# A change to a kernel

A Trainium2 kernel in raw Bass. Each change is traced through the code before it is run; then its result is given, and at the end why.

## The inputs

From the reference program:

~~~python
kernel_name = 'mk_xattn_seq_d4_seqx_r8_4ece1c'
~~~

The reference program's inputs, by name, type and shape:

~~~text
x: float32 [4, 256, 160]
ctx_768: float32 [4, 512, 96]
L0_xattn_Wq: float32 [160, 160]
L0_xattn_Wk: float32 [96, 160]
L0_xattn_Wv: float32 [96, 160]
L0_xattn_Wo: float32 [160, 160]
L0_xattn_bo: float32 [160]
L1_xattn_n1_g: float32 [160]
L1_xattn_n1_b: float32 [160]
L1_xattn_q1: float32 [160, 160]
L1_xattn_k1: float32 [160, 160]
L1_xattn_v1: float32 [160, 160]
L1_xattn_o1_w: float32 [160, 160]
L1_xattn_o1_b: float32 [160]
L1_xattn_n2_g: float32 [160]
L1_xattn_n2_b: float32 [160]
L1_xattn_q2: float32 [160, 160]
L1_xattn_k2: float32 [96, 160]
L1_xattn_v2: float32 [96, 160]
L1_xattn_o2_w: float32 [160, 160]
L1_xattn_o2_b: float32 [160]
L1_xattn_n3_g: float32 [160]
L1_xattn_n3_b: float32 [160]
L1_xattn_ff_w1: float32 [160, 1280]
L1_xattn_ff_b1: float32 [1280]
L1_xattn_ff_w2: float32 [640, 160]
L1_xattn_ff_b2: float32 [160]
L2_xattn_Wq: float32 [160, 160]
L2_xattn_Wk: float32 [96, 160]
L2_xattn_Wv: float32 [96, 160]
L2_xattn_Wq_ca: float32 [4, 160]
L2_xattn_Wk_ca: float32 [96, 160]
L2_xattn_Wv_ca: float32 [96, 160]
L2_xattn_Wout: float32 [160, 160]
L2_xattn_b_out: float32 [160]
L3_xattn_n1_g: float32 [160]
L3_xattn_n1_b: float32 [160]
L3_xattn_q1: float32 [160, 160]
L3_xattn_k1: float32 [160, 160]
L3_xattn_v1: float32 [160, 160]
L3_xattn_o1_w: float32 [160, 160]
L3_xattn_o1_b: float32 [160]
L3_xattn_n2_g: float32 [160]
L3_xattn_n2_b: float32 [160]
L3_xattn_q2: float32 [160, 160]
L3_xattn_k2: float32 [96, 160]
L3_xattn_v2: float32 [96, 160]
L3_xattn_o2_w: float32 [160, 160]
L3_xattn_o2_b: float32 [160]
L3_xattn_n3_g: float32 [160]
L3_xattn_n3_b: float32 [160]
L3_xattn_ff_w1: float32 [160, 1280]
L3_xattn_ff_b1: float32 [1280]
L3_xattn_ff_w2: float32 [640, 160]
L3_xattn_ff_b2: float32 [160]
~~~

## The kernel

This version passes the check below. Parts that the changes do not touch are left out, as marked.

~~~python
from contextlib import ExitStack
import numpy as np
import concourse.bass as bass
from concourse import mybir
F32 = mybir.dt.float32
FR = mybir.dt.float32r
ALU = mybir.AluOpType
ACT = mybir.ActivationFunctionType
AX = mybir.AxisListType
B, SQ, D = 4, 256, 160
SK, C = 512, 96
P = 128
TQ = SQ // P
DH = D // 2
FF = 4 * D
# ... lines 16 to 19 left out
PAIRS = B // 2
ATT = {
    0: dict(kind="cross", H=20, dh=8, sr=32, nq=SQ, nk=SK, hps=2, hpm=1),
# ... lines 23 to 34 stand in the diff
N_CONST = 8
# ... lines 36 to 46 stand in the diff
W_MAIN = {"q0": (0, 160), "o0": (160, 320), "q3": (320, 480), "o3": (480, 640)}
W_BLOCK = {"qkv": (0, 480), "o1": (480, 640), "q2": (640, 800), "o2": (800, 960), "w1": (960, 2240)}
W_CTX = {0: (0, 320), 3: (320, 640), "ca": (640, 960)}
BIAS = {0: 0, 1: 1, 2: 2, "ff1": 3, 3: 4, 5: 5, 6: 6, "ff3": 7}
# ... lines 51 to 56 stand in the diff
    out, j = [], 0
    for i, s in enumerate(one):
# ... lines 59 to 63 left out
def background(ph, b):
    def ctx_keys(u):
        s = []
        for pair in range(2):
# ... lines 68 to 79 stand in the diff
        if (tag, b) == LAST_FEED:
            return ([("ln", tag, b), ("x_bias", tag, b), ("norm", tag, b), ("h_tr", tag, b)]
                    + [(kind, tag, b, i) for i in range(3) for kind in ("ff_g", "ff_a")] + [("ff_o", tag, b)])
        return ([("ln", tag, b), ("x_bias", tag, b), ("norm", tag, b), ("h_tr", tag, b)] + [("ff_g", tag, b, i) for i in range(3)] + [("gelu", tag, b)]
                + [("ff_a", tag, b, i) for i in range(3)] + [("ff_o", tag, b)])
    if ph == -1:
        return [[[("ctx_tr", b)] + ctx_keys(0), [("x_bias", 0, b), ("h_tr", 0, b)] + queries(0)]]
    if ph == 0:
        return [[output(0) + [("ln", 1, b), ("x_bias", 1, b), ("norm", 1, b), ("h_tr", 1, b)] + own_keys(1)]]
# ... lines 89 to 95 stand in the diff
    if ph == 4:
        return [[output(5) + [("ln", 6, b), ("x_bias", 6, b), ("norm", 6, b), ("h_tr", 6, b)] + queries(6), ctx_keys(6)]]
    last = [output(6) + feed("ff3") + [("store", b)]]
# ... lines 99 to 104 left out
def plan():
    quads, slots, span = [], [], {}
    for r in range(PAIRS):
        for ph, us in enumerate(PHASES):
            for b in (2 * r, 2 * r + 1):
                first = len(slots)
                for u in us:
                    a = ATT[u]
                    n_c = -(-a["nk"] // P)
# ... lines 114 to 126 stand in the diff
        due[step] = (s, rank, len(due))
    for q in quads:
        n, s0 = q["n"], q["start"]
        w = FIRST_W if q["first"] else len(quads[n - 1]["slots"])
# ... lines 131 to 144 stand in the diff
    for r in range(PAIRS):
        for ph in range(len(PHASES)):
            for b in (2 * r, 2 * r + 1):
                if ph + 1 < len(PHASES):
                    hi = span[ph + 1, b][0]
                else:
                    hi = span[0, b + 2][0] if r + 1 < PAIRS else total + TAIL
                if PHASES[ph] == (4, 3):
                    q = [q for q in quads if q["b"] == b and q["u"] == 4][-1]
                    windows.append((q["slots"][-1] + PV_LAG + 1, span[ph, b][1] + C_SPAN, [[last_rows(b)]], ("oev", q["n"])))
                windows.append((span[ph, b][1] + PV_LAG + 1, hi, background(ph, b),
# ... lines 156 to 162 stand in the diff
        b = parts[0][0][0][1 if parts[0][0][0][0] == "ctx_tr" else 2]
# ... lines 164 to 166 left out
    order = simulate(quads, slots, due, stages)
    return order, quads, slots
def takes_buffer(step):
    kind = step[0]
    if kind in ("kv_proj", "qkv_proj", "k_tr", "x_keys"):
        u, b = (4, step[1]) if kind == "x_keys" else step[1:3]
        last = kind == "k_tr" and step[4] == (1 if ATT[u]["sr"] == 64 else 2)
        return "ks", (u, b, step[3] // 2 if kind == "kv_proj" else step[3] if kind == "k_tr" else 0), last
    if kind in ("ff_g", "gelu", "ff_a", "ff_o"):
        return "gate", step[2], kind == "ff_o"
# ... lines 177 to 184 stand in the diff
    kind = step[0]
# ... lines 186 to 216 stand in the diff
        if step[1] == 4 and kind == "q_tr":
# ... lines 218 to 223 left out
    if kind in ("ff_g", "ff_a"):
        n = min(2, FC - 2 * step[3])
        return n * f32(2 * SQ), (act if kind == "ff_g" else dve)(*n * [SQ])
    return {
        "ctx_tr": (4 * TR, act(32, 512)), "kv_proj": (f32(320), act(320, 160)),
# ... lines 229 to 235 stand in the diff
        "store": (0, []),
    }[kind]
LINK = 60
# ... lines 239 to 286 stand in the diff
            u, b, pr = step[1:4]
# ... lines 288 to 295 stand in the diff
            return [("o_nat", step[1], step[2], i) for i in range(1 if step[1] == 3 else 3)]
# ... lines 297 to 301 left out
        if kind in ("ln", "x_bias"):
# ... lines 303 to 307 left out
        if kind in ("ff_g", "ff_a"):
# ... lines 309 to 315 left out
        chain = {"c_tr": ("o_nat", 4, step[1], 0), "c_q": ("c_tr", step[1]), "c_s": ("c_q", step[1]),
                 "c_norm": ("c_s", step[1]),
# ... lines 318 to 323 stand in the diff
    heads = [list(x) for x in streams]
    while any(heads) or any(stages) or any(map(any, active)) or any(active_low):
# ... lines 326 to 329 left out
        for li in heads + active[0] + active[1] + active_low:
# ... lines 331 to 340 left out
            if step[0] in SPARE and len(uses) >= N_SP:
                if uses[-N_SP] not in done:
                    continue
# ... lines 344 to 350 stand in the diff
        li.pop(0)
# ... lines 352 to 354 left out
            held[lock[0]] = None if lock[2] else lock[1]
# ... lines 356 to 365 stand in the diff
        elif step[0] in SPARE:
# ... lines 367 to 369 left out
    return order
# ... lines 371 to 380 stand in the diff
             6: ("o_proj", 5), "ff3": ("o_proj", 6)}
# ... lines 382 to 387 left out
def build(nc, io):
    order, quads, slots = plan()
# ... lines 390 to 396 stand in the diff
                seen[name] = seen.get(name, 0) + 1
                value[name, step] = seen[name]
        if step[0] in SPARE:
# ... lines 400 to 403 left out
    with ExitStack() as ctx:
        def sb(name, shape, dt=F32):
            return ctx.enter_context(nc.sbuf_tensor(name, shape, dt))
        def sem(name):
            return ctx.enter_context(nc.semaphore(name))
# ... lines 409 to 422 left out
        identr = sb("identr", [P, P], FR)
# ... lines 424 to 427 left out
        def two(name, shape, dt=F32):
            return PAIRS * [sb(f"{name}{i}", shape, dt) for i in range(2)]
# ... lines 430 to 434 left out
        natc = sb("natc", [C, D])
# ... lines 436 to 442 stand in the diff
        qs8 = two("qs8", [P, TQ + 1, 8, 64], FR)
        qT = two("qT", [P, 5, SQ], FR)
        qTc = two("qTc", [P, 4, C], FR)
        mx = two("mx", [P, TQ + 1, 20])
        oT = two("oT", [P, 5, SQ])
        oTc = two("oTc", [P, 2, C])
        kbd = two("kbd", [DH, 2, 32])
# ... lines 450 to 456 stand in the diff
        mv = two("mv", [P, TQ, 2])
# ... lines 458 to 461 left out
        cs = sb("cs", [C, 32])
        cmax = sb("cmax", [C, 8])
        cpT = sb("cpT", [32, SQ])
# ... lines 465 to 471 stand in the diff
        s_ca = [sem(f"last_rows_in{b}") for b in range(B)]
        s_blk = [sem(f"block_weights{i}") for i in range(2 * PAIRS)]
        s_used = sem("probs_used")
        dve_link = sem("dve_link")
        act_link = sem("act_link")
        pool_link = sem("pool_link")
        s_out = sem("stored")
# ... lines 479 to 507 stand in the diff
        def query_stack(u, b):
            return qs20[b] if ATT[u]["sr"] == 32 else qs8[b]
        def block_in(eng, u, b):
            eng.wait_ge(s_blk[2 * (b // 2) + (0 if u in (1, 2) else 1)], 48)
        def wts(name, lo=0, hi=None):
# ... lines 513 to 518 left out
        with nc.Block() as block:
            @block.sync
            def _(sp):
# ... lines 522 to 525 left out
                for dst, src in ((wm, "w_main"), (lncols, "lncols"), (kmask, "kmask")):
                    sp.dma_start(dst[:, :, :], io[src]).then_inc(s_w, 16)
                for dst, src in ((cols, "cols"), (wqca, "w_qca"), (spread, "spread"), (vmask, "vmask")):
                    sp.dma_start(dst[:, :], io[src]).then_inc(s_w, 16)
                sp.dma_start(bias[:, :], io["bias"].broadcast_to([P, 8 * D])).then_inc(s_w, 16)
            @block.scalar
            def _(act):
                act.wait_ge(s_ident, 16)
                nc.scalar.activation(identr[:, :], ident[:, :], ACT.Copy).then_inc(s_setup, 1)
# ... lines 535 to 541 stand in the diff
                nc.vector.memset(v8[0][:, :, :, 20:21], 1.0)
# ... lines 543 to 556 left out
        with nc.Block() as block:
            @block.sync
            def _(sp):
                def block_weights(k):
                    sp.dma_start(wb[:, :, :], io["w_blk"][k % 2]).then_inc(s_blk[k], 16)
                    for dst, src in ((wd, "w_down"), (wbc, "w_blkc")):
                        sp.dma_start(dst[:, :], io[src][k % 2]).then_inc(s_blk[k], 16)
                def last_rows_in(b):
                    sp.dma_start(ca_n[b][:, :], io["ctx"][b][NENC:SK, :]).then_inc(s_ca[b], 16)
# ... lines 566 to 568 left out
                for b in range(2):
# ... lines 570 to 589 stand in the diff
                    elif step[0] == "ff_o" and step[2] % 2 == 1 and step != ("ff_o", "ff3", B - 1):
                        taken(sp, step)
                        block_weights(2 * (step[2] // 2) + (1 if step[1] == "ff1" else 2))
                    elif step[0] == "store":
                        b = step[1]
                        taken(sp, ("ff_o", "ff3", b))
                        sp.dma_start(io["out"][b].rearrange("(t r) d -> r t d", r=P), x[b][:, :, :]).then_inc(s_out, 16)
# ... lines 597 to 601 left out
            def _(pe):
# ... lines 603 to 610 left out
                for step in order:
                    kind = step[0]
                    if kind == "st":
                        s = step[1]
                        sl = slots[s]
# ... lines 616 to 629 stand in the diff
                        u, b = quads[n]["u"], quads[n]["b"]
# ... lines 631 to 647 stand in the diff
                        u, b, qd = quads[n]["u"], quads[n]["b"], quads[n]["qd"]
# ... lines 649 to 682 stand in the diff
                    elif kind == "ctx_tr":
                        b = step[1]
                        bank, full = take(step)
# ... lines 686 to 758 left out
                    elif kind == "ca_q":
# ... lines 760 to 762 left out
                        pe.matmul(bank[0:C, 0:D], ca_n[b][:, :], wqca[:, :], start=True, stop=True).then_inc(full, 1)
                    elif kind == "q_tr":
                        _, u, b, gg = step
                        bank, full = take(step)
                        if ATT[u]["kind"] == "self":
                            for t in range(TQ):
# ... lines 769 to 776 stand in the diff
                            for i, (t, rows) in enumerate(q_tiles(u)):
                                mm = pe.matmul(bank[:, k * nq + i * P:k * nq + i * P + rows],
                                               query_stack(u, b)[0:rows, t, g * of(u):(g + 1) * of(u), :].rearrange("p h s -> p (h s)"),
                                               identr[0:rows, 0:rows], start=True, stop=True)
                        mm.then_inc(full, 1)
# ... lines 782 to 875 left out
            def _(act):
# ... lines 877 to 881 left out
                for step in order:
# ... lines 883 to 929 left out
                    elif kind == "k_tr":
                        _, u, b, pr, gg = step
                        bank, free = filled(act, step)
                        ng = ATT[u]["H"] // of(u)
# ... lines 934 to 940 stand in the diff
# ... lines 941 to 964 left out
                    elif kind == "q_proj":
# ... lines 966 to 968 left out
                        split_high(query_stack(u, b), 0, TQ, P, dh, "q", bank[:, 0:TQ * D]).then_inc(S["q_high"], 1)
                    elif kind == "ca_q":
                        b = step[1]
                        bank, free = filled(act, step)
                        split_high(qs8[b], TQ, TQ + 1, C, 20, "q", bank[0:C, 0:D]).then_inc(S["q_high"], 1)
                    elif kind == "q_tr":
# ... lines 975 to 981 stand in the diff
                        nc.scalar.activation(dst, bank[:, 0:w], ACT.Copy).then_inc(free, 1)
# ... lines 983 to 999 left out
            def _(dve):
                links = [0]
                def link(ins):
                    links[0] += 1
                    ins.then_inc(dve_link, 1)
                    dve.wait_ge(dve_link, links[0])
# ... lines 1006 to 1010 left out
                def step_low(step):
# ... lines 1012 to 1030 left out
                    ins.then_inc(done, 1)
                for step in order:
                    kind = step[0]
                    if kind == "max":
                        _, n, i = step
                        u, b = quads[n]["u"], quads[n]["b"]
                        a = ATT[u]
# ... lines 1038 to 1067 stand in the diff
                        b = step[1]
                        dve.wait_ge(S["k_high"], value["k_high", step])
                        split_low(ks8, 0, TQ, P, 20, "k", x[b][:, :, :].rearrange("p t d -> p (t d)")).then_inc(S["x_split"], 1)
# ... lines 1071 to 1084 left out
                    elif kind == "o_nat":
# ... lines 1086 to 1101 left out
                        else:
                            for t in range(TQ):
                                ins = nc.vector.tensor_tensor(nat[b][:, t, P:D].rearrange("p (h d) -> p h d", d=dh),
# ... lines 1105 to 1112 left out
                    elif kind == "ff_a":
# ... lines 1114 to 1119 left out
                        for k, m in enumerate(range(2 * i, min(2 * i + 2, FC))):
                            c = (0 if tag == "ff1" else 2 * FC) + m
                            ins = nc.vector.scalar_tensor_tensor(out=gate[:, m, :], in0=bank[:, k * SQ:(k + 1) * SQ],
# ... lines 1123 to 1156 left out
            def _(pool):
                links = 6
                for step in order:
                    kind = step[0]
                    if kind == "ln":
                        b = step[2]
                        pool.wait_ge(S["var_ready"], value["var_ready", step])
                        links += 1
# ... lines 1165 to 1174 stand in the diff
                            taken(pool, (*ROWS_FROM[tag], b))
                        else:
# ... lines 1177 to 1179 left out
                            if b >= 2:
                                taken(pool, ("ff_o", "ff3", b - 2))
# ... lines 1182 to 1197 stand in the diff
    w = {k: np.asarray(v) for k, v in inputs.items()}
# ... lines 1199 to 1234 left out
~~~

## The check

Each version is built for the chip and then run in the instruction-level simulator with its race detector on. The run must end, and the outputs must be finite and agree with the reference within bounds. A version can fail by a data race, a semaphore race, a deadlock, NaN or inf, wrong values, a read of memory that it has not written, or a refusal by the build. The simulator fills memory that was never written with NaN and refuses most reads of bytes that still belong to an earlier tile.

## Change 1, to the kernel above

~~~diff
--- before.py
+++ after.py
@@ -23,12 +23,11 @@
     1: dict(kind="self", H=20, dh=8, sr=32, nq=SQ, nk=SQ, hps=2, hpm=2),
     2: dict(kind="cross", H=20, dh=8, sr=32, nq=SQ, nk=SK, hps=2, hpm=1),
     3: dict(kind="enc", H=8, dh=20, sr=64, nq=SQ, nk=NENC, hps=2, hpm=1),
-    4: dict(kind="ca", H=8, dh=20, sr=64, nq=C, nk=SQ, hps=4, hpm=2),
+    4: dict(kind="ca", H=8, dh=20, sr=64, nq=C, nk=SQ, hps=2, hpm=2),
     5: dict(kind="self", H=20, dh=8, sr=32, nq=SQ, nk=SQ, hps=2, hpm=2),
     6: dict(kind="cross", H=20, dh=8, sr=32, nq=SQ, nk=SK, hps=2, hpm=1),
 }
 PHASES = [(0,), (1,), (2,), (4, 3), (5,), (6,)]
-MTR_DUE = 0
 WARM_UP = 8
 LAST_FEED = ("ff3", B - 1)
 C_SPAN = 0
@@ -36,11 +35,11 @@
 N_ST = 2
 N_SP = 3
 N_MX = 2
-N_P = 6
-RING = 4
+N_P = 10
+RUN = 2
 PV_LAG = 2
 FIRST_W = 3
-K_LEAD = 4
+Q_LEAD = 4
 TAIL = 40
 BG_LEAD = 11
 M_LEAD = 8
@@ -51,6 +50,20 @@
 LNS = {1: 0, 2: 1, "ff1": 2, 5: 3, 6: 4, "ff3": 5}
 def chunk_rows(nk, c):
     return min(P, nk - P * c)
+def of(u):
+    return P // ATT[u]["sr"]
+def half(u, h):
+    return h % of(u) // (of(u) // 2)
+def same_half(u, qd):
+    hs = range(4 * qd, 4 * qd + 4)
+    return [[h for h in hs if half(u, h) == k] for k in range(2)]
+def runs(u):
+    n_c = -(-ATT[u]["nk"] // P)
+    return [list(range(c, min(c + RUN, n_c))) for c in range(0, n_c, RUN)]
+def items_of(u, qd):
+    a, tiles = ATT[u], q_tiles(u)
+    per = [[(t, rows, hs[i:i + a["hpm"]]) for i in range(0, 2, a["hpm"]) for t, rows in tiles] for hs in same_half(u, qd)]
+    return [item for both in zip(per[1], per[0]) for item in both]
 def q_tiles(u):
     return [(t, P) for t in range(TQ)] if ATT[u]["nq"] == SQ else [(TQ, ATT[u]["nq"])]
 def merge(one, other):
@@ -68,12 +81,16 @@
             s += [("kv_proj", u, b, t) for t in (2 * pair, 2 * pair + 1)]
             s += [("k_tr", u, b, pair, gg) for gg in range(3 if ATT[u]["sr"] == 32 else 2)]
         return s
+    def query_rows(u, n):
+        if ATT[u]["sr"] == 64:
+            return [("q_tr", u, b, gg) for gg in range(n)]
+        return [(kind, u, b, gg) for gg in range(n) for kind in ("q_tr", "qdma")]
     def queries(u):
         n = 3 if ATT[u]["sr"] == 32 else 2
-        return [("m_zero", u, b), ("q_proj", u, b)] + [("q_tr", u, b, gg) for gg in range(n)]
+        return [("q_proj", u, b)] + query_rows(u, n)
     def own_keys(u):
-        return ([("m_zero", u, b)] + [("qkv_proj", u, b, t) for t in range(TQ)] + [("k_tr", u, b, 0, gg) for gg in range(3)]
-                + [("q_tr", u, b, gg) for gg in range(3)])
+        return ([("qkv_proj", u, b, t) for t in range(TQ)] + [("k_tr", u, b, 0, gg) for gg in range(3)]
+                + query_rows(u, 3))
     def output(u):
         return [("o_nat", u, b, i) for i in range(3)] + [("o_tr", u, b), ("o_proj", u, b)]
     def feed(tag):
@@ -89,7 +106,7 @@
     if ph == 1:
         return [[output(1) + [("ln", 2, b), ("x_bias", 2, b), ("norm", 2, b), ("h_tr", 2, b)] + queries(2), ctx_keys(2)]]
     if ph == 2:
-        return [[output(2) + feed("ff1"), [("m_zero", 4, b), ("ca_q", b), ("q_tr", 4, b, 0)] + ctx_keys(3) + [("ca_kv", b)]],
+        return [[output(2) + feed("ff1"), [("ca_q", b), ("q_tr", 4, b, 0)] + ctx_keys(3) + [("ca_kv", b)]],
                 [[("x_keys", b), ("k_tr", 4, b, 0, 0), ("k_tr", 4, b, 0, 1)], [("x_bias", 3, b), ("h_tr", 3, b)] + queries(3)]]
     if ph == 3:
         return [[[("o_nat", 3, b, 0), ("o_tr", 3, b), ("c_o", b), ("o_proj", 3, b), ("ln", 5, b), ("x_bias", 5, b), ("norm", 5, b), ("h_tr", 5, b)] + own_keys(5)]]
@@ -114,13 +131,11 @@
                     for qd in range(a["H"] // 4):
                         n, start = len(quads), len(slots)
                         for c in range(n_c):
-                            for h in range(4 * qd, 4 * qd + 4, a["hps"]):
-                                slots.append(dict(n=n, u=u, b=b, c=c, heads=list(range(h, h + a["hps"])),
-                                                  last=c == n_c - 1 and h + a["hps"] == 4 * qd + 4))
+                            for k, heads in enumerate(same_half(u, qd)):
+                                slots.append(dict(n=n, u=u, b=b, c=c, heads=heads, last=c == n_c - 1 and k == 1))
                         quads.append(dict(n=n, b=b, u=u, qd=qd, start=start, n_c=n_c, first=start == first,
                                           slots=list(range(start, len(slots))),
-                                          items=[(t, rows, list(range(h, h + a["hpm"])))
-                                                 for h in range(4 * qd, 4 * qd + 4, a["hpm"]) for t, rows in q_tiles(u)]))
+                                          items=items_of(u, qd)))
                 span[ph, b] = (first, len(slots))
     due = {}
     def put(s, rank, step):
@@ -131,14 +146,14 @@
         hi = s0 - M_LEAD
         lo = hi - w
         m = len(q["items"])
-        put(lo - K_LEAD, 0, ("kdma", n))
         for i in range(m):
             put(lo + (i * w) // m, 1, ("max", n, i))
         put(hi, 2, ("negm", n))
-        put(hi + MTR_DUE, 3, ("mtr", n))
-        for c in range(q["n_c"]):
-            last = max(s for s in q["slots"] if slots[s]["c"] == c)
-            put(last + PV_LAG, 2, ("pv", n, c))
+        put(hi, 3, ("mtr", n))
+        put(hi, 4, ("mdma", n))
+        for i, cs in enumerate(runs(q["u"])):
+            last = max(s for s in q["slots"] if slots[s]["c"] == cs[-1])
+            put(last + PV_LAG, 2, ("pv", n, i))
         put(q["slots"][-1] + PV_LAG, 3, ("oev", n))
     total = len(slots)
     windows = [(-80, 0, background(-1, 0), None), (0, span[0, 1][0], background(-1, 1), None)]
@@ -156,7 +171,7 @@
                                 ("oev", [q["n"] for q in quads if q["b"] == b and q["u"] in PHASES[ph]][-1])))
     stages = [[], []]
     for lo, hi, parts, after in windows:
-        hi -= M_LEAD + FIRST_W + K_LEAD + 1
+        hi -= M_LEAD + FIRST_W + Q_LEAD + 1
         steps = [s for lists in parts for s in spread_lists(lists)]
         for i, s in enumerate(steps):
             put(lo - BG_LEAD + (i * max(hi - lo, 1)) / len(steps), 4, s)
@@ -177,8 +192,6 @@
     if kind in ("c_tr", "c_q", "c_s", "c_norm", "c_p", "c_o") or kind == "o_nat" and step[1] == 4:
         return "c", step[2 if kind == "o_nat" else 1], kind == "c_o"
     return None
-def dirty(quads, n):
-    return n >= RING and ATT[quads[n]["u"]]["sr"] == 32 and ATT[quads[n - RING]["u"]]["sr"] == 64
 def spread_lists(lists):
     return merge(*lists) if len(lists) == 2 else lists[0]
 def cost(step, quads):
@@ -186,31 +199,29 @@
     act = lambda *ns: [("act", sum(60 + 0.834 * n for n in ns))]
     dve = lambda *ns: [("dve", sum(60 + 1.05 * n for n in ns))]
     f32 = lambda n: 1.67 * n
-    if kind in ("kdma", "max", "negm", "mtr", "pv", "oev"):
+    if kind in ("max", "negm", "mtr", "mdma", "pv", "oev"):
         q = quads[step[1]]
         u = q["u"]
         a = ATT[u]
-        dh, nq, nk, groups = a["dh"], a["nq"], a["nk"], 4 * a["sr"] // P
+        nq, nk = a["nq"], a["nk"]
     elif kind in ("kv_proj", "k_tr", "q_tr", "q_proj", "qkv_proj", "o_nat") and len(step) > 2:
         a = ATT[step[1]]
         n_g = a["H"] * a["sr"] // P
-    if kind == "kdma":
-        return 0, [("dma", 2600)]
-    if kind == "clear":
-        return 0, [("pool", 2400)]
+    if kind in ("qdma", "mdma"):
+        return 0, [("dma", 400)]
     if kind == "low":
         return 0, dve(*{"kv_proj": [160], "qkv_proj": [160, 160], "q_proj": [320], "ca_q": [160]}[step[1][0]])
     if kind == "max":
         rows = a["hpm"] * nk
-        return 4 + 0.417 * rows, [("dve", 60 + 1.05 * rows)]
+        return 4 + 0.45 * rows, [("dve", 60 + 1.05 * rows)]
     if kind == "negm":
         return 0, [("dve", 280)]
     if kind == "mtr":
-        return TR * groups * len(q_tiles(u)), dve(groups * nq)
+        return TR, dve(P)
     if kind == "st":
-        return 218, act(512)
+        return 236, act(512)
     if kind == "pv":
-        return 4 * nq * 0.47, []
+        return len(runs(u)[step[2]]) * nq * 1.57, []
     if kind == "oev":
         return 0, act(nq)
     if kind in ("k_tr", "q_tr"):
@@ -229,7 +240,7 @@
         "q_proj": (f32(640), act(640)), "qkv_proj": (f32(960), act(320, 320, 160)),
         "h_tr": (4 * TR, act(256, 256)), "o_tr": (4 * TR, act(256, 256)),
         "o_proj": (f32(640), dve(320)), "ln": (0, [("dve", 760), ("pool", 910)]), "norm": (0, dve(200, 200)),
-        "x_bias": (0, [("pool", 821)]), "m_zero": (0, [("pool", 340)]), "x_keys": (0, act(640, 320) + dve(320)),
+        "x_bias": (0, [("pool", 821)]), "x_keys": (0, act(640, 320) + dve(320)),
         "gelu": (0, [("act", 3700)]), "ff_o": (f32(10 * D), dve(320)), "ca_q": (f32(160), act(320)),
         "ca_kv": (350, dve(32, 32, 160)), "c_tr": (2 * TR, act(96, 96)), "c_q": (f32(4 * 96), act(96, 96)),
         "c_s": (f32(64), dve(32, 32) + act(32)), "c_norm": (0, dve(32, 8, 32)), "c_p": (f32(256), act(256)), "c_o": (f32(512), dve(256, 256)),
@@ -239,48 +250,41 @@
 TR = 109
 HANDOFF = 210
 DMA_LATENCY = 2000
+MODE = 95
 def simulate(quads, slots, due, stages):
-    streams = [[("st", s) for s in range(len(slots))], [], [], [], []]
+    streams = [[("st", s) for s in range(len(slots))], [], [], []]
     for q in quads:
         n = q["n"]
-        streams[1] += [("kdma", n)] + [("max", n, i) for i in range(len(q["items"]))] + [("negm", n)]
-        streams[2].append(("mtr", n))
-        if dirty(quads, n):
-            streams[4].append(("clear", n))
-        streams[3] += [("pv", n, c) for c in range(q["n_c"])] + [("oev", n)]
-    last_of, produced = {}, {}
-    for step in due:
-        if step[0] in ("k_tr", "q_tr"):
-            last_of[step[:3]] = step
+        streams[1] += [("max", n, i) for i in range(len(q["items"]))] + [("negm", n)]
+        streams[2] += [("mtr", n), ("mdma", n)]
+        streams[3] += [("pv", n, i) for i in range(len(runs(q["u"])))] + [("oev", n)]
     pv_of = {}
     for q in quads:
-        for c in range(q["n_c"]):
+        for i, cs in enumerate(runs(q["u"])):
             for s in q["slots"]:
-                if slots[s]["c"] == c:
-                    pv_of[s] = ("pv", q["n"], c)
+                if slots[s]["c"] in cs:
+                    pv_of[s] = ("pv", q["n"], i)
     def needs(step):
         kind = step[0]
-        if kind == "kdma":
-            q = quads[step[1]]
-            return ([last_of["k_tr", q["u"], q["b"]]] + ([("st", quads[q["n"] - RING]["slots"][-1])] if q["n"] >= RING else [])
-                    + ([("clear", q["n"])] if dirty(quads, q["n"]) else []))
-        if kind == "clear":
-            return [("st", quads[step[1] - RING]["slots"][-1])]
+        if kind == "qdma":
+            return [("q_tr", *step[1:])]
         if kind == "max":
-            q = quads[step[1]]
-            return [last_of["q_tr", q["u"], q["b"]], ("kdma", q["n"])]
+            return operands(quads[step[1]])
         if kind == "negm":
-            return [("max", step[1], len(quads[step[1]]["items"]) - 1)]
+            return [("max", step[1], len(quads[step[1]]["items"]) - 1)] + ([("mtr", step[1] - 2)] if step[1] >= 2 else [])
         if kind == "mtr":
-            return [("negm", step[1])]
+            return [("negm", step[1])] + ([("mdma", step[1] - 2)] if step[1] >= 2 else [])
+        if kind == "mdma":
+            return [("mtr", step[1])]
         if kind == "st":
             s = step[1]
-            return [("mtr", slots[s]["n"])] + ([("st", s - N_ST)] if s >= N_ST else []) + ([pv_of[s - N_P]] if s >= N_P else [])
+            return [("mdma", slots[s]["n"])] + ([("st", s - N_ST)] if s >= N_ST else []) + ([pv_of[s - N_P]] if s >= N_P else [])
         if kind == "pv":
-            return ([("st", max(s for s in quads[step[1]]["slots"] if slots[s]["c"] == step[2]))]
+            cs = runs(quads[step[1]]["u"])[step[2]]
+            return ([("st", max(s for s in quads[step[1]]["slots"] if slots[s]["c"] == cs[-1]))]
                     + ([("oev", step[1] - 1)] if step[1] and step[2] == 0 else []))
         if kind == "oev":
-            return [("pv", step[1], quads[step[1]]["n_c"] - 1)]
+            return [("pv", step[1], len(runs(quads[step[1]]["u"])) - 1)]
         if kind == "kv_proj":
             return [("ctx_tr", step[2])]
         if kind == "k_tr":
@@ -288,8 +292,7 @@
             return [("x_keys", b)] if u == 4 else [("low", ("qkv_proj", u, b, 1))] if ATT[u]["kind"] == "self" else [("low", ("kv_proj", u, b, 2 * pr + 1))]
         if kind == "q_tr":
             u, b = step[1:3]
-            return [("low", ("ca_q", b) if u == 4 else ("qkv_proj", u, b, 1) if ATT[u]["kind"] == "self" else ("q_proj", u, b)),
-                    ("m_zero", u, b)]
+            return [("low", ("ca_q", b) if u == 4 else ("qkv_proj", u, b, 1) if ATT[u]["kind"] == "self" else ("q_proj", u, b))]
         if kind in ("q_proj", "qkv_proj"):
             return [("h_tr", step[1], step[2])]
         if kind == "o_tr":
@@ -318,6 +321,19 @@
                  "c_p": ("c_norm", step[1]), "c_o": ("c_p", step[1]), "store": ("ff_o", "ff3", step[1])}
         return [chain[kind]] if kind in chain else []
     clock = dict(pe=0, act=0, dve=0, pool=0, dma=0)
+    mode, lanes = "full", [0, 0]
+    def lane(step):
+        if step[0] == "st":
+            return half(slots[step[1]]["u"], slots[step[1]]["heads"][0])
+        if step[0] == "max":
+            return half(quads[step[1]]["u"], quads[step[1]]["items"][step[2]][2][0])
+        return None
+    def shape(step):
+        return "rows" if step[0] in ("st", "max") else "columns" if step[0] in ("pv", "mtr") else "full"
+    def pe_free(step):
+        if shape(step) != mode:
+            return max(lanes) + MODE
+        return max(clock["pe"], max(lanes) if mode != "rows" else lanes[lane(step)])
     done, order, uses, maxes = {}, [], [], []
     active, active_low = [[], []], []
     held = {}
@@ -344,7 +360,7 @@
                 start = max(start, done[uses[-N_SP]])
             if step[0] == "max" and len(maxes) >= N_MX:
                 start = max(start, done[maxes[-N_MX]])
-            key = (max(start, clock["pe"]), due.get(step)) if cost(step, quads)[0] else (max(start, clock["pe"]), (-10**6, 0, 0))
+            key = (max(start, pe_free(step)), due.get(step)) if cost(step, quads)[0] else (max(start, clock["pe"]), (-10**6, 0, 0))
             if best is None or key < best[0]:
                 best = (key, start, li, step)
         key, start, li, step = best
@@ -356,10 +372,15 @@
         pe, after = cost(step, quads)
         t = start
         if pe:
-            t = clock["pe"] = max(start, clock["pe"]) + pe
+            begin = max(start, pe_free(step))
+            mode, t = shape(step), begin + pe
+            if mode == "rows":
+                lanes[lane(step)], clock["pe"] = t, begin + (pe / 2 if step[0] == "st" else 0)
+            else:
+                lanes, clock["pe"] = [t, t], t
         for eng, ns in after:
             t = clock[eng] = max(t + HANDOFF, clock[eng]) + ns
-        done[step] = t + (DMA_LATENCY if step[0] == "kdma" else HANDOFF)
+        done[step] = t + (DMA_LATENCY if step[0] in ("qdma", "mdma") else HANDOFF)
         if step[0] in LOW:
             uses.append(("low", step))
             active_low.append([("low", step)])
@@ -371,10 +392,16 @@
 SPARE = {"ctx_tr", "kv_proj", "k_tr", "q_proj", "q_tr", "qkv_proj", "o_nat", "o_tr", "o_proj", "h_tr", "ff_g", "ff_a",
          "ff_o", "ca_q", "ca_kv", "c_tr", "c_q", "c_s", "c_p", "c_o", "mtr"}
 LOW = {"kv_proj", "qkv_proj", "q_proj", "ca_q"}
+def operands(q):
+    u, b, qd = q["u"], q["b"], q["qd"]
+    gg = qd // 2 if ATT[u]["sr"] == 32 else qd
+    pairs = 2 if ATT[u]["nk"] > SQ else 1
+    query = ("q_tr", 4, b, 0) if u == 4 else ("qdma" if ATT[u]["sr"] == 32 else "q_tr", u, b, gg)
+    return [("k_tr", u, b, pr, gg) for pr in range(pairs)] + [query]
 SIGNALS = {
     "scores_full": {"st"}, "probs_ready": {"st"}, "max_full": {"max"}, "max_taken": {"max"}, "negm_ready": {"negm"},
     "out_full": {"pv_last"}, "out_taken": {"oev"}, "k_high": {"kv_proj", "x_keys", "qkv_proj"}, "x_split": {"x_keys"},
-    "q_high": {"q_proj", "ca_q"}, "m_zeroed": {"m_zero"}, "cleared": {"clear"}, "x_biased": {"x_bias"}, "var_ready": {"ln"},
+    "q_high": {"q_proj", "ca_q"}, "x_biased": {"x_bias"}, "var_ready": {"ln"},
     "rstd_ready": {"ln"}, "xn_ready": {"norm"}, "gate_ready": {"gelu"}, "c_exp": {"c_s"}, "c_probs": {"c_norm"},
 }
 ROWS_FROM = {1: ("o_proj", 0), 2: ("o_proj", 1), "ff1": ("o_proj", 2), 3: ("ff_o", "ff1"), 5: ("o_proj", 3),
@@ -390,7 +417,7 @@
     value, seen, turn, uses = {}, {}, {}, 0
     for step in order:
         kinds = {step[0]}
-        if step[0] == "pv" and step[2] == -(-ATT[quads[step[1]]["u"]]["nk"] // P) - 1:
+        if step[0] == "pv" and step[2] == len(runs(quads[step[1]]["u"])) - 1:
             kinds.add("pv_last")
         for name, by in SIGNALS.items():
             if kinds & by:
@@ -436,7 +463,8 @@
         hT = two("hT", [DH, 2, SQ])
         ctxT = two("ctxT", [C, SK])
         caT8 = two("caT8", [C, 32])
-        kdense = two("kdense", [P, 5, SK])
+        kdense = two("kdense", [P, 5, SK], FR)
+        kca = two("kca", [P, 2, SQ], FR)
         v20 = two("v20", [P, 4, 20, 9])
         v8 = two("v8", [P, 6, 8, 21])
         qs20 = two("qs20", [P, TQ, 20, 32], FR)
@@ -450,7 +478,9 @@
         vbd = two("vbd", [32, D])
         ks20 = sb("ks20", [P, 2, 20, 32], FR)
         ks8 = sb("ks8", [P, 2, 8, 64], FR)
-        ring = sb("ring", [P, RING, 4, SK], FR)
+        qpad = two("qpad", [P, 2, 5, SQ], FR)
+        mn = [sb(f"mn{i}", [P, TQ, 8], FR) for i in range(2)]
+        mT = [sb(f"mT{i}", [8 * TQ, P], FR) for i in range(2)]
         probs = sb("probs", [P, N_P, 512])
         gate = sb("gate", [P, FC, SQ])
         stats = two("stats", [P, TQ, 6])
@@ -465,7 +495,8 @@
         S = {name: sem(name) for name in SIGNALS}
         spare_full = [sem(f"spare_full{i}") for i in range(N_SP)]
         spare_taken = [sem(f"spare_taken{i}") for i in range(N_SP)]
-        ring_in = [sem(f"ring_in{i}") for i in range(RING)]
+        qpad_in = [[sem(f"padded_queries_in{i}_{gg}") for gg in range(3)] for i in range(2)]
+        m_in = [sem(f"max_rows_in{i}") for i in range(2)]
         s_in = [sem(f"inputs_in{b}") for b in range(B)]
         s_x = [sem(f"rows_in{b}") for b in range(B)]
         s_ident, s_wc = sem("ident_in"), sem("context_weights_in")
@@ -479,29 +510,43 @@
         s_w = sem("weights_in")
         s_setup = sem("setup_done")
         s_warm = sem("zeros_ready")
-        def of(u):
-            return P // ATT[u]["sr"]
-        def region(u, h):
-            return h % 4 if of(u) == 4 else 2 * (h % 2) + h % 4 // 2
-        def key_op(n, h):
-            return ring[:, n % RING, region(quads[n]["u"], h), :]
-        ring_dmas = {n: 4 * (n // RING + 1) for n in range(len(quads))}
+        def side(u, h):
+            k = half(u, h)
+            return slice(64 * k, 64 * k + 64)
+        def key_op(u, b, h):
+            g = h // of(u)
+            if u == 4:
+                return (kca[b][:, g, :] if g < 2 else kdense[b][:, 4, (g - 2) * SQ:(g - 1) * SQ])[side(u, h), :]
+            return kdense[b][side(u, h), g, :]
+        def query_op(u, b, h):
+            g = h // of(u)
+            if ATT[u]["sr"] == 32:
+                return qpad[b][side(u, h), h % 2, g, :]
+            return (qTc if u == 4 else qT)[b][side(u, h), g, :]
+        def query_dst(u, b):
+            return qTc[b] if ATT[u]["kind"] == "ca" else qT[b]
+        def classes(u):
+            return of(u)
+        padded, n_dma = {}, {}
+        for step in order:
+            if step[0] == "qdma":
+                k = (step[2] % 2, step[3])
+                n_dma[k] = n_dma.get(k, 0) + 4
+                padded[step] = 16 * n_dma[k]
+        m_landed, n_dma = {}, [0, 0]
+        for q in quads:
+            n_dma[q["n"] % 2] += classes(q["u"]) * len(q_tiles(q["u"]))
+            m_landed[q["n"]] = 16 * n_dma[q["n"] % 2]
         used_after, count = {}, 0
         for step in order:
             if step[0] == "pv":
                 for s in quads[step[1]]["slots"]:
-                    if slots[s]["c"] == step[2]:
+                    if slots[s]["c"] in runs(quads[step[1]]["u"])[step[2]]:
                         if slots[s]["last"]:
                             used_after[s] = (S["out_full"], step[1] + 1)
                         else:
                             count += 1
                             used_after[s] = (s_used, count)
-        def query_op(u, b):
-            return qTc[b] if ATT[u]["kind"] == "ca" else qT[b]
-        def dense_keys(u, b, g):
-            if u == 4:
-                return oT[b][:, 2 + g, :] if g < 2 else kdense[b][:, 4, (g - 2) * SQ:(g - 1) * SQ]
-            return kdense[b][:, g, :]
         def taken(eng, step):
             b, k = turn[step]
             eng.wait_ge(spare_taken[b], k + 1)
@@ -535,7 +580,8 @@
             @block.vector
             def _(dve):
                 nc.vector.memset(probs[:, 0, :], 0.0).then_inc(s_warm, 1)
-                nc.vector.memset(ring[:, :, :, :].bitcast(F32), 0.0)
+                nc.vector.memset(qpad[0][:, :, :, :].bitcast(F32), 0.0)
+                nc.vector.memset(qpad[1][:, :, :, :].bitcast(F32), 0.0)
                 nc.vector.memset(pv_ps[:, :], 0.0)
                 nc.vector.memset(v20[0][:, :, :, 8:9], 1.0)
                 nc.vector.memset(v20[1][:, :, :, 8:9], 1.0)
@@ -570,20 +616,28 @@
                     last_rows_in(b)
                 block_weights(0)
                 for step in order:
-                    if step[0] == "kdma":
+                    if step[0] == "qdma":
+                        _, u, b, gg = step
+                        g0, g1 = 2 * gg, min(2 * gg + 2, 5)
+                        taken(sp, ("q_tr", u, b, gg))
+                        for j in range(4):
+                            rows = slice(32 * j, 32 * j + 32)
+                            sp.dma_start(qpad[b][rows, j % 2, g0:g1, :].bitcast(F32),
+                                         qT[b][rows, g0:g1, :].bitcast(F32)).then_inc(qpad_in[b % 2][gg], 16)
+                    elif step[0] == "mdma":
                         n = step[1]
                         u, b, qd = quads[n]["u"], quads[n]["b"], quads[n]["qd"]
-                        a = ATT[u]
-                        taken(sp, [s for s in order if s[0] == "k_tr" and s[1] == u and s[2] == b][-1])
-                        if n >= RING:
-                            sp.wait_ge(S["scores_full"], quads[n - RING]["slots"][-1] + 1)
-                        if dirty(quads, n):
-                            sp.wait_ge(S["cleared"], value["cleared", ("clear", n)])
-                        for h in range(4 * qd, 4 * qd + 4):
-                            j, g = h % of(u), h // of(u)
-                            rows = slice(a["sr"] * j, a["sr"] * (j + 1))
-                            sp.dma_start(ring[rows, n % RING, region(u, h), 0:a["nk"]].bitcast(F32),
-                                         dense_keys(u, b, g)[rows, 0:a["nk"]]).then_inc(ring_in[n % RING], 16)
+                        k, sr, dh = classes(u), ATT[u]["sr"], ATT[u]["dh"]
+                        taken(sp, ("mtr", n))
+                        for i, (t, rows) in enumerate(q_tiles(u)):
+                            for j in range(k):
+                                src = mT[n % 2][8 * i + j:8 * i + 8:k, 0:rows].bitcast(F32)
+                                at = slice(sr * j + 3 * dh, sr * j + 3 * dh + 2)
+                                if sr == 32:
+                                    dst = qpad[b][at, j % 2, qd, i * P:i * P + rows].bitcast(F32)
+                                else:
+                                    dst = query_dst(u, b)[at, 2 * qd:2 * qd + 2, i * P:i * P + rows].bitcast(F32)
+                                sp.dma_start(dst, src).then_inc(m_in[n % 2], 16)
                     elif step[0] == "ctx_tr" and step[1] + 2 < B:
                         taken(sp, step)
                         context_in(sp, step[1] + 2)
@@ -616,14 +670,13 @@
                         n, u, b, c = sl["n"], sl["u"], sl["b"], sl["c"]
                         a = ATT[u]
                         if s == quads[n]["start"]:
-                            taken(pe, ("mtr", n))
+                            pe.wait_ge(m_in[n % 2], m_landed[n])
                         if s >= N_ST:
                             pe.wait_ge(S["probs_ready"], slot_value("probs_ready", s - N_ST))
                         kr = chunk_rows(a["nk"], c)
                         for i, h in enumerate(sl["heads"]):
                             mm = pe.matmul(st_ps[s % N_ST][0:kr, i * a["nq"]:(i + 1) * a["nq"]],
-                                           key_op(n, h)[:, c * P:c * P + kr], query_op(u, b)[:, h // of(u), :],
-                                           start=True, stop=True)
+                                           key_op(u, b, h)[:, c * P:c * P + kr], query_op(u, b, h), start=True, stop=True)
                         mm.then_inc(S["scores_full"], 1)
                     elif kind == "max":
                         _, n, i = step
@@ -631,17 +684,19 @@
                         a = ATT[u]
                         t, rows, heads = quads[n]["items"][i]
                         if i == 0:
-                            last = [s for s in order if s[0] == "q_tr" and s[1] == u and s[2] == b][-1]
-                            taken(pe, last)
-                            pe.wait_ge(ring_in[n % RING], 16 * ring_dmas[n])
+                            for made in operands(quads[n]):
+                                if made[0] == "qdma":
+                                    pe.wait_ge(qpad_in[b % 2][made[3]], padded[made])
+                                else:
+                                    taken(pe, made)
                         o = value["max_full", step] - 1
                         if o >= N_MX:
                             pe.wait_ge(S["max_taken"], o - N_MX + 1)
                         tt = 0 if t == TQ else t
                         for j, h in enumerate(heads):
                             mm = pe.matmul(mx_ps[o % N_MX][0:rows, j * a["nk"]:(j + 1) * a["nk"]],
-                                           query_op(u, b)[:, h // of(u), tt * P:tt * P + rows],
-                                           key_op(n, h)[:, 0:a["nk"]], start=True, stop=True)
+                                           query_op(u, b, h)[:, tt * P:tt * P + rows], key_op(u, b, h)[:, 0:a["nk"]],
+                                           start=True, stop=True)
                         mm.then_inc(S["max_full"], 1)
                     elif kind == "mtr":
                         n = step[1]
@@ -649,34 +704,33 @@
                         a = ATT[u]
                         bank, full = take(step)
                         pe.wait_ge(S["negm_ready"], value["negm_ready", ("negm", n)])
-                        gs = range(4 * qd // of(u), (4 * qd + 4) // of(u))
-                        for k, g in enumerate(gs):
-                            for i, (t, rows) in enumerate(q_tiles(u)):
-                                mm = pe.matmul(bank[:, k * a["nq"] + i * P:k * a["nq"] + i * P + rows],
-                                               query_stack(u, b)[0:rows, t, g * of(u):(g + 1) * of(u), :].rearrange("p h s -> p (h s)"),
-                                               identr[0:rows, 0:rows], start=True, stop=True)
-                        mm.then_inc(full, 1)
+                        tiles = q_tiles(u)
+                        rows = tiles[0][1]
+                        pe.matmul(bank[0:8 * len(tiles), 0:rows], mn[n % 2][0:rows, 0:len(tiles), :].rearrange("p t m -> p (t m)"),
+                                  identr[0:rows, 0:rows], start=True, stop=True).then_inc(full, 1)
                     elif kind == "pv":
-                        _, n, c = step
+                        _, n, k = step
                         u, b, qd = quads[n]["u"], quads[n]["b"], quads[n]["qd"]
                         a = ATT[u]
-                        mine = [s for s in quads[n]["slots"] if slots[s]["c"] == c]
-                        if c == 0 and n:
+                        n_c = -(-a["nk"] // P)
+                        mine = [s for s in quads[n]["slots"] if slots[s]["c"] in runs(u)[k]]
+                        if k == 0 and n:
                             pe.wait_ge(S["out_taken"], n)
                         pe.wait_ge(S["probs_ready"], slot_value("probs_ready", mine[-1]))
-                        if c == 0 and qd == 0:
+                        if k == 0 and qd == 0:
                             last = [s for s in order if s[0] in ("kv_proj", "qkv_proj", "x_keys") and
                                     (s[1:3] == (u, b) if s[0] != "x_keys" else (u == 4 and s[1] == b))][-1]
                             pe.wait_ge(S["k_high"], value["k_high", last])
-                        kr = chunk_rows(a["nk"], c)
                         for s in mine:
+                            c = slots[s]["c"]
+                            kr = chunk_rows(a["nk"], c)
                             for i, h in enumerate(slots[s]["heads"]):
                                 j = h % 4
                                 v = v20[b][0:kr, c, h, :] if a["dh"] == 8 else v8[b][0:kr, c + (4 if u == 4 else 0), h, :]
                                 mm = pe.matmul(pv_ps[32 * j:32 * j + a["dh"] + 1, 0:a["nq"]], v,
                                                probs[0:kr, s % N_P, i * a["nq"]:(i + 1) * a["nq"]],
-                                               start=(c == 0), stop=(c == -(-a["nk"] // P) - 1), tile_position=(0, 32 * j))
-                            if s == mine[-1] and c == -(-a["nk"] // P) - 1:
+                                               start=(c == 0), stop=(c == n_c - 1), tile_position=(0, 32 * j))
+                            if slots[s]["last"]:
                                 mm.then_inc(S["out_full"], 1)
                             else:
                                 mm.then_inc(s_used, 1)
@@ -769,8 +823,6 @@
                                 taken(pe, ("qkv_proj", u, b, t))
                         else:
                             taken(pe, ("ca_q", b) if u == 4 else ("q_proj", u, b))
-                        if gg == 0:
-                            pe.wait_ge(S["m_zeroed"], value["m_zeroed", ("m_zero", u, b)])
                         ng = ATT[u]["H"] // of(u)
                         nq = ATT[u]["nq"]
                         for k, g in enumerate(range(4) if u == 4 else range(2 * gg, min(2 * gg + 2, ng))):
@@ -934,7 +986,7 @@
                         n = min(2, ng - 2 * gg)
                         w = chunk_rows(ATT[u]["nk"], 2 * pr) + chunk_rows(ATT[u]["nk"], 2 * pr + 1)
                         if u == 4:
-                            dst = (oT[b][:, 2:4, :] if gg == 0 else kdense[b][:, 4, :].rearrange("p (g k) -> p g k", g=2))
+                            dst = (kca[b][:, :, :] if gg == 0 else kdense[b][:, 4, :].rearrange("p (g k) -> p g k", g=2))
                         else:
                             dst = kdense[b][:, 2 * gg:2 * gg + n, pr * SQ:pr * SQ + w]
                         nc.scalar.activation(dst, bank[:, 0:n * SQ].rearrange("p (g k) -> p g k", g=n)[:, :, 0:w], ACT.Copy).then_inc(free, 1)
@@ -975,7 +1027,7 @@
                         _, u, b, gg = step
                         bank, free = filled(act, step)
                         if u == 4:
-                            dst, w = qTc[b][:, :, :].rearrange("p g q -> p (g q)"), 4 * C
+                            dst, w = query_dst(u, b)[:, :, :].rearrange("p g q -> p (g q)"), 4 * C
                         else:
                             n = min(2, ATT[u]["H"] // of(u) - 2 * gg)
                             dst, w = qT[b][:, 2 * gg:2 * gg + n, :].rearrange("p g q -> p (g q)"), n * SQ
@@ -1038,30 +1090,29 @@
                         t, rows, heads = quads[n]["items"][i]
                         o = value["max_full", step]
                         dve.wait_ge(S["max_full"], o)
-                        nc.vector.tensor_reduce(mx[b][0:rows, t, heads[0]:heads[-1] + 1],
+                        nc.vector.tensor_reduce(mx[b][0:rows, t, heads[0]:heads[-1] + 1:heads[-1] - heads[0] or 1],
                                                 mx_ps[(o - 1) % N_MX][0:rows, 0:a["hpm"] * a["nk"]].rearrange("p (h k) -> p h k", k=a["nk"]),
                                                 AX.X, ALU.max).then_inc(S["max_taken"], 1)
                     elif kind == "negm":
                         n = step[1]
                         u, b, qd = quads[n]["u"], quads[n]["b"], quads[n]["qd"]
-                        dh = ATT[u]["dh"]
                         tiles = q_tiles(u)
                         t0, t1, rows = tiles[0][0], tiles[-1][0] + 1, tiles[0][1]
                         dve.wait_ge(S["max_taken"], value["max_taken", ("max", n, len(quads[n]["items"]) - 1)])
                         m = mx[b][0:rows, t0:t1, 4 * qd:4 * qd + 4]
-                        st = query_stack(u, b)[0:rows, t0:t1, 4 * qd:4 * qd + 4, :]
-                        link(nc.vector.tensor_scalar(st[:, :, :, 3 * dh], m, -1.0, None, ALU.mult))
-                        nc.vector.scalar_tensor_tensor(out=st[:, :, :, 3 * dh + 1], in0=m, scalar=-1.0,
-                                                       in1=st[:, :, :, 3 * dh].bitcast(F32),
+                        out = mn[n % 2][0:rows, 0:t1 - t0, :]
+                        link(nc.vector.tensor_scalar(out[:, :, 0:4], m, -1.0, None, ALU.mult))
+                        nc.vector.scalar_tensor_tensor(out=out[:, :, 4:8], in0=m, scalar=-1.0, in1=out[:, :, 0:4].bitcast(F32),
                                                        op0=ALU.mult, op1=ALU.subtract).then_inc(S["negm_ready"], 1)
                     elif kind == "mtr":
                         n = step[1]
                         u, b, qd = quads[n]["u"], quads[n]["b"], quads[n]["qd"]
                         bank, done = filled(dve, step)
-                        g0, g1 = 4 * qd // of(u), (4 * qd + 4) // of(u)
-                        nq = ATT[u]["nq"]
-                        nc.vector.tensor_copy(query_op(u, b)[:, g0:g1, :].rearrange("p g q -> p (g q)"),
-                                              bank[:, 0:(g1 - g0) * nq]).then_inc(done, 1)
+                        if n >= 2:
+                            dve.wait_ge(m_in[n % 2], m_landed[n - 2])
+                        tiles = q_tiles(u)
+                        top, rows = 8 * len(tiles), tiles[0][1]
+                        nc.vector.tensor_copy(mT[n % 2][0:top, 0:rows], bank[0:top, 0:rows]).then_inc(done, 1)
                     elif kind == "low":
                         step_low(step[1])
                     elif kind == "x_keys":
@@ -1165,10 +1216,6 @@
                         nc.gpsimd.tensor_scalar(rstd[b][:, :], mv[b][:, :, 1], EPS, None, ALU.add).then_inc(pool_link, 1)
                         pool.wait_ge(pool_link, links)
                         nc.gpsimd.tensor_tensor(rstd[b][:, :], rstd[b][:, :], halfpow[:, :], ALU.pow).then_inc(S["rstd_ready"], 1)
-                    elif kind == "clear":
-                        n = step[1]
-                        pool.wait_ge(S["scores_full"], quads[n - RING]["slots"][-1] + 1)
-                        nc.gpsimd.memset(ring[:, n % RING, :, :].bitcast(F32), 0.0).then_inc(S["cleared"], 1)
                     elif kind == "x_bias":
                         _, tag, b = step
                         if tag != 0:
@@ -1182,16 +1229,6 @@
                         c = BIAS[tag] * D
                         nc.gpsimd.tensor_tensor(xb[b][:, :, :], x[b][:, :, :],
                                                 bias[:, c:c + D].unsqueeze(1).broadcast_to([P, TQ, D]), ALU.add).then_inc(S["x_biased"], 1)
-                    elif kind == "m_zero":
-                        _, u, b = step
-                        first = [q["n"] for q in quads if q["u"] == u and q["b"] == b][0]
-                        before = [q["n"] for q in quads[:first] if q["b"] % 2 == b % 2 and
-                                  (q["u"] == u if u in (3, 4) else ATT[q["u"]]["sr"] == 32)]
-                        if before:
-                            taken(pool, ("mtr", before[-1]))
-                        tiles = q_tiles(u)
-                        dh = ATT[u]["dh"]
-                        nc.gpsimd.memset(query_stack(u, b)[:, tiles[0][0]:tiles[-1][0] + 1, :, 3 * dh:3 * dh + 2].bitcast(F32), 0.0).then_inc(S["m_zeroed"], 1)
 def kernel(**inputs):
     import concourse.bacc as bacc
     from concourse.bass_utils import run_bass_kernel_spmd
~~~

### Trace

1. The diff in order.
- `ATT[4]` hps 4 to 2; `N_P` 6 to 10; `RING` becomes `RUN = 2`; `K_LEAD` becomes `Q_LEAD`.
- New `of`, `half`, `same_half`, `items_of`: head grouping by 64-row half; new `runs`: a unit's chunks grouped in runs of two.
- `query_rows` adds `qdma`; `m_zero`, `kdma` and `clear` go; `mdma` is new; `pv` goes per run of two chunks.
- Plan, costs, `needs` and simulate follow; `operands` names what `max` waits on.
- Buffers: `ring` out; `kdense` becomes FR; `kca`, `qpad`, `mn`, `mT` added. Semaphores: `ring_in`, `m_zeroed`, `cleared` out; `qpad_in` (6), `m_in` (2) in.
- SP: `qdma` and `mdma` copies. PE: 64-row score and max matmuls, small `mtr`, `pv` loop. ACT: `k_tr` into `kca`. DVE: strided max, `negm` into `mn`, `mtr` into `mT`. Pool: clear and zero steps removed.

2. Grouping. With sr=32, `of`=4 and `half` is (h%4)//2, so qd 0 gives [[0,1],[2,3]]. With sr=64, `of`=2 and `half` is h%2, giving [[0,2],[1,3]]. `side` then selects partitions 0:64 or 64:128. For sr=64 that is one whole head; for sr=32 it is two heads.

3. Does a 64-row sr=32 contraction mix two heads? `query_op` takes `qpad[b][side, h % 2, g, :]`, and `qdma` writes rows 32j:32j+32 only at index `j % 2`. For h=0, rows 0:32 hold head 0 and rows 32:64 at index 0 keep the setup `memset(qpad[0]...)` zeros. For h=3, rows 96:128 at index 1 are filled and 64:96 at index 1 are zero. `mdma` uses the same `j % 2`, so the zeros survive every unit. Closed.

4. Can two row tiles write one PSUM bank together? The Trainium skill's PSUM page says that different row tiles colliding in one bank raise an error. Each quad has 2·n_c slots, so `start` is always even, and `st_ps[s % N_ST]` holds half 0 in bank 0 and half 1 in bank 1. `items_of` alternates half 1, half 0; item counts are 4 (self), 8 (cross, enc), 2 (ca), all even. Hence `mx_ps[o % 2]` also keeps one half per bank throughout. `scores_full` stays meaningful because matmuls complete in program order, per the TensorE page. Closed by parity.

5. Row maxima. The reduce writes `heads[0]:heads[-1]+1:step`: [2,3] step 1, [1,3] step 2, a single head step `0 or 1` = 1. Sizes match hpm. `negm` writes high parts at 0:4 and residues at 4:8, with `link` between. `mtr` gives [16, 128], or [8, 96] for u=4; stationary and moving are both FR and start at partition 0. The output and the copy into `mT[0:top, 0:rows]` agree.

6. Does `mdma` put each row where its head reads it? sr=32, j=1, i=1: `mT[9:16:4]` is rows 9 and 13, high and residue of head 1, going to partitions 56:58, index 1, group qd. sr=64, j=0: `mT[0:8:2]` is high 0, high 2, residue 0, residue 2; the destination is two partitions by groups 2qd, 2qd+1. Row-major order is the same. The shapes are [4, rows] against [2, 2, rows], equal counts, different ranks; whether the builder matches flattened elements is not in the printed lines. This is a residual refusal risk, not a shown fault. Partitions come from dim 0 on both sides, as the SBUF and DMA pages ask.

7. Counts on `m_in`. An sr=32 quad issues 4·2=8 copies, 128; u=3 issues 4, 64; u=4 issues 2, 32. `m_landed` sums `classes * tiles` by n parity, the same numbers. Could n and n+2 share increments? DVE waits `m_landed[n - 2]` before writing `mT[n%2]`, and SP waits `taken(sp, ("mtr", n))`, so the earlier group has landed in full first. `st` waits for its own total at `quads[n]["start"]`. Closed.

8. `qpad_in[b%2][gg]`: 4 copies, 64 per use. `max` waits `padded[made]`, with `gg = qd // 2`; qd 0 to 4 reach all three gg. The next write of that slice follows a query projection that depends on every output of the previous unit, hence on its scores. The queries of batch b+2 come after `("ff_o", "ff3", b)` in `order`, which PE follows. `qT` rewrites likewise follow `max` steps that saw the copies land.

9. Is `mdma` ordered after the max reads of the same rows? `negm` waits the last `max_taken`, `mtr` waits `negm_ready`, SP waits `mtr`. The rows that max reads are those which `q_tr` produced with zero in the max columns. Those columns were zeroed by `m_zero` before; now `negm` no longer dirties the stack, so an initial clear suffices. That clear would be in lines 543 to 556, left out. Columns 26 to 31 of each sr=32 stack fed earlier transposes and `m_zero` never covered them, which is consistent with a fuller clear but does not show it for columns 24 and 25.

10. `kdense` is now read by scores directly, so later `k_tr` copies could overwrite it. `ctx_keys(2)` is in a list parallel to `output(1)`. Its window carries an `("oev", ...)` gate of the unit before, so its PE transposes come after all those score matmuls in `order`; ACT waits for that bank's full count, and matmuls complete in order. For u=4, `kca` has its own storage; `kdense[:, 4, :]` is disjoint from u=3's groups 0 to 3, and `k_tr` for u=5 is gated by the phase's last `oev`. Closed. The placement of batch b+2's first keys is in left-out lines.

11. `operands`: u=4 uses `k_tr(4,b,0,qd)` covering groups 2qd, 2qd+1; u=3, with 508 keys, has two pairs; self has one. Each named step exists. `st` follows `max` on PE.

12. `pv`: nk=512 gives runs [0,1],[2,3], four slots each; `used_after` walks the same slots in the same order as PE increments, `last` going to `out_full`. `start=(c == 0)` is per head, and each head is its own 32-partition quadrant, so no clear reaches another. Ten `probs` slots cover an eight-slot quad. ACT's waits are left out but index `used_after`.

13. `mn[n%2]`: `needs` puts `mtr n-2` before `negm n`; DVE already waited for that transpose's bank before copying, so the read is over. SP's chain `mdma n-2`, `mtr n`, `mdma n` is in `needs`, so SP, DVE and PE follow one topological order. No cycle appears.

14. Removed waits: the `m_zeroed`, `cleared` and `ring_in` waits go with their producers; none is left printed. Space: `ring` frees 32768 bytes per partition; additions are 20480+4096+128+1024+8192=33920, so growth is 1152. No total can be formed.

15. Weighing: no certain fault was found. The possible ones are the [4, rows] to [2, 2, rows] copy, then the unseen clear of the stack. The riskiest new access is the `mdma` write into live query rows, closed by `negm`'s `max_taken` wait before it and `pe.wait_ge(m_in[n % 2], m_landed[n])` after it. A pass is expected.

Verdict before the run: it passes the check (chance of passing: 72 in 100).

### Result

The version passed the check.

## Why change 1 passed

A near version failed with a semaphore race:

~~~text
SemaphoreRace: PE (I-1517) waits for semaphore $123 padded_queries_in0 >= 64, which can be met by SP (I-134) (incremented it to 16), SP (I-135) (incremented it to 32), SP (I-136) (incremented it to 48), SP (I-137) (incremented it to 64) and also by SP (I-139) (incremented it to 80), SP (I-140) (incremented it to 96), SP (I-141) (incremented it to 112), SP (I-142) (incremented it to 128): on hardware the wait may pass after either.
~~~

From that version to this one:

~~~diff
--- before.py
+++ after.py
@@ -496,5 +496,5 @@
         spare_full = [sem(f"spare_full{i}") for i in range(N_SP)]
         spare_taken = [sem(f"spare_taken{i}") for i in range(N_SP)]
-        qpad_in = [sem(f"padded_queries_in{i}") for i in range(2)]
+        qpad_in = [[sem(f"padded_queries_in{i}_{gg}") for gg in range(3)] for i in range(2)]
         m_in = [sem(f"max_rows_in{i}") for i in range(2)]
         s_in = [sem(f"inputs_in{b}") for b in range(B)]
@@ -528,9 +528,10 @@
         def classes(u):
             return of(u)
-        padded, n_dma = {}, [0, 0]
+        padded, n_dma = {}, {}
         for step in order:
             if step[0] == "qdma":
-                n_dma[step[2] % 2] += 4
-                padded[step] = 16 * n_dma[step[2] % 2]
+                k = (step[2] % 2, step[3])
+                n_dma[k] = n_dma.get(k, 0) + 4
+                padded[step] = 16 * n_dma[k]
         m_landed, n_dma = {}, [0, 0]
         for q in quads:
@@ -623,5 +624,5 @@
                             rows = slice(32 * j, 32 * j + 32)
                             sp.dma_start(qpad[b][rows, j % 2, g0:g1, :].bitcast(F32),
-                                         qT[b][rows, g0:g1, :].bitcast(F32)).then_inc(qpad_in[b % 2], 16)
+                                         qT[b][rows, g0:g1, :].bitcast(F32)).then_inc(qpad_in[b % 2][gg], 16)
                     elif step[0] == "mdma":
                         n = step[1]
@@ -686,5 +687,5 @@
                             for made in operands(quads[n]):
                                 if made[0] == "qdma":
-                                    pe.wait_ge(qpad_in[b % 2], padded[made])
+                                    pe.wait_ge(qpad_in[b % 2][made[3]], padded[made])
                                 else:
                                     taken(pe, made)
~~~

The easiest place to break was the completion count of the padded-query copies. `qdma` runs once per `gg`, three times per unit with `sr` 32, and each run issues four copies of 16, so 64. Only `taken(sp, ("q_tr", u, b, gg))` stands between two runs on SP, and it does not wait for earlier copies to land.

The near version counted all three runs on `qpad_in[b % 2]`. Its message shows PE I-1517 waiting for `padded_queries_in0 >= 64`, which SP I-134 to I-137 could meet and also I-139 to I-142, the second run counted on that semaphore, which is the next `gg` of the same unit. The deciding rule is the message's: different increments may meet one wait. The Trainium skill's DMA page agrees: two DMAs in flight on one semaphore can fill each other's count, so it asks for one semaphore per in-flight slot.

Here `.then_inc(qpad_in[b % 2][gg], 16)`, `n_dma` keyed by `(step[2] % 2, step[3])` and `pe.wait_ge(qpad_in[b % 2][made[3]], padded[made])` give each `gg` its own count. Reuse by a later unit is ordered: `operands` makes `max` wait for every `gg` of a unit, within a batch the next unit's queries derive from that unit's output, and from batch 2 on the first unit's queries come after `("ff_o", "ff3", b - 2)` in `order`, which PE follows. `m_in` alternates two semaphores, and `dve.wait_ge(m_in[n % 2], m_landed[n - 2])` orders their reuse. Chip: not run.

The trace in hindsight. Step 8 decided it, with 4 copies and 64 per use of `qpad_in[b%2][gg]`, plus ordered reuse by the next unit. It tested reuse only across units and did not ask whether two `gg` runs of one unit overlap, which is the near version's fault; the separate semaphores answer that. Step 7 asked the matching question for `m_in` and closed it. The recounts hold: 128, 64 and 32 per quad, and growth of 33920 - 32768 = 1152 bytes.

The pass settles step 6's doubt: the build accepted the [4, rows] to [2, 2, rows] copy. Step 9 rested on a left-out clear of the query stacks, and steps 10 and 12 partly on left-out placement and ACT waits; the check found no fault there.

To carry over. When one unit's copies are split into groups that a consumer awaits separately, check that groups in flight together count on separate semaphores, and that each semaphore's next use is ordered after the wait for its previous count or after the increments which that wait counted.
